# A change to a kernel

A Trainium2 kernel in raw Bass. Each change is traced through the code before it is run; then its result is given, and at the end why.

## The inputs

From the reference program:

~~~python
kernel_name = 'mk_xattn_ffn_d2_seqx_r4_c2a5bc'
~~~

The reference program's inputs, by name, type and shape:

~~~text
x: float32 [2, 1024, 256]
ctx_768: float32 [2, 77, 192]
mask_BxS2_bk0: bool [2, 77]
L0_xattn_ln_x_g: float32 [192]
L0_xattn_ln_x_b: float32 [192]
L0_xattn_ln_l_g: float32 [256]
L0_xattn_ln_l_b: float32 [256]
L0_xattn_qn_g: float32 [64]
L0_xattn_kn_g: float32 [64]
L0_xattn_Wq: float32 [256, 256]
L0_xattn_Wkv: float32 [512, 192]
L0_xattn_Wlkv: float32 [512, 256]
L0_xattn_Wo: float32 [256, 256]
L0_xattn_bo: float32 [256]
L0_ffn_W1: float32 [1024, 256]
L0_ffn_b1: float32 [1024]
L0_ffn_W2: float32 [256, 1024]
L0_ffn_b2: float32 [256]
L0_ffn_scale: float32 []
L1_xattn_Wq: float32 [256, 512]
L1_xattn_Wk: float32 [192, 512]
L1_xattn_Wv: float32 [192, 512]
L1_xattn_Wo: float32 [512, 256]
L1_xattn_bo: float32 [256]
L1_ffn_router_w: float32 [8, 256]
L1_ffn_w1: float32 [8, 256, 1024]
L1_ffn_b1: float32 [8, 1024]
L1_ffn_w2: float32 [8, 1024, 256]
L1_ffn_b2: float32 [8, 256]
~~~

## The kernel

This version passes the check below. Parts that the changes do not touch are left out, as marked.

~~~python
from contextlib import ExitStack
import concourse.bass as bass
from concourse import mybir
F32 = mybir.dt.float32
F32R = mybir.dt.float32r
BF16 = mybir.dt.bfloat16
I32 = mybir.dt.int32
U32 = mybir.dt.uint32
U8 = mybir.dt.uint8
ALU = mybir.AluOpType
ACT = mybir.ActivationFunctionType
AX = mybir.AxisListType
# ... lines 13 to 21 left out
SIZE = {F32: 4, F32R: 4, I32: 4, U32: 4, BF16: 2, U8: 1}
# ... lines 23 to 62 left out
def build(nc, A, out, y_dram):
    with ExitStack() as root:
# ... lines 65 to 67 left out
        bank = [ps[:, i, :] for i in range(8)]
        base = (nc.sbuf_base + 63) // 64 * 64
# ... lines 70 to 81 left out
        R0 = Arena(base)
# ... lines 83 to 106 left out
        gc = RP("gc", [SC, 2, DC])
        ctxT = RP("ctxT", [128, 2, SC + 1])
        qkn = RP("qkn", [128, 8, 4, 2, DH])
        kcn = RP("kcn", [SC, H0, 2, DH])
        qkr = [RP("qkr0", [128, 4, 256])]
        sq = [RP(f"sq{i}", [128, 256]) for i in range(2)]
        ssq = RP("ssq", [128, 3, 2, 16])
        ssc = RP("ssc", [SC, 3, H0])
        kc = RP("kc", [128, 82])
        RA = Arena(RP.at)
        wo_at = RA.at
        wo = [RA(f"wo{i}", [128, 2, D], F32R)[:, :, :] for i in range(2)]
        sqc = Arena(RA.at)("sqc", [SC, 256])
        OT = [[RA(f"OT{j}{i}", [128, D], F32R) for i in range(2)] for j in range(2)]
        qa_at = RA.at
        QA = RA("QA", [128, H0, S], F32R)
        QB = RA("QB", [65, H0, S], F32R)
        KA = RA("KA", [128, H0, NK], F32R)
        va_at = RA.at
        VA = [RA("VA0", [128, 9, H0, 65])]
        KB = RA("KB", [65, H0, NK], F32R)
        VA.append(RA("VA1", [128, 9, H0, 65]))
        gg = RA("gg", [128, 3])
        mrow = RA("mrow", [128, B, 80], U8)
        mcol8 = RA("mcol8", [SC, B], U8)
        mcol = RA("mcol", [SC, B])
        mx = RA("mx", [128, 2, 8], F32R)
        PT = [RA(f"PT{i}", [128, 512]) for i in range(4)]
        on_at = RA.at
        ON = [RA("ON0", [128, 8, D]), Arena(va_at)("ON1", [128, 8, D])]
        stage = Arena(on_at)
        wo_in, wv_in = (stage(n, [128, 2, D])[:, :, :] for n in ("wo_in", "wv_in"))
        wqk_in = stage("wqk_in", [128, 2, 512])[:, :, :]
        row0 = RA("row0", [128, D])
        rec = RA("rec", [128, 8])
        qkr.append(RA("qkr1", [128, 4, 256]))
        HALVES = [(wqk, wqk_in, slice(0, 256)), (wv, wv_in, slice(0, 256)), (wqk, wqk_in, slice(256, 512)), (wo, wo_in, slice(0, 256))]
        s2 = Arena(R0.at)
        w1 = s2("w1", [128, 2, FF])
        lrow = s2("lrow", [128, 16, D], F32R)
        w1e = [s2(f"w1e{i}", [128, 2, FF], F32R) for i in range(2)]
        b1c = s2("b1c", [128, 8])
        scl = s2("scl", [128, 1])
        htmp2 = s2("htmp2", [128, 512])
        assert s2.at <= wo_at
        s2 = Arena(qa_at)
        hT = [[s2(f"hT{j}{i}", [128, 8, 512], F32R) for i in range(2)] for j in range(2)]
        w2 = s2("w2", [128, 8, D])
        w2e = [s2(f"w2e{i}", [128, 8, D], F32R) for i in range(2)]
        htmp = [s2(f"htmp{i}", [128, 512]) for i in range(2)] + [htmp2]
        lsp = s2("lsp", [17, 512])
        rows17 = [t[0:17, :] for t in (tsp[1], lsp)]
        s3 = Arena(R0.at)
        wqT = s3("wqT", [128, 4, D])
        wkv = s3("wkv", [128, 2, 2, 512])
        wo1 = s3("wo1", [128, 4, D])
        cT = s3("cT", [128, 2, B, 80])
        KD = s3("KD", [128, B, 4, 2 * SC])
        sm = s3("sm", [128, 3, 3, 8])
        xf = s3("xf", [128, 2, 512])
        yr = s3("yr", [128, 4, D])
        WK = [s3(f"WK{i}", [128, B, 2, 616], F32R) for i in range(2)]
        assert s3.at <= qa_at
        s3 = Arena(qa_at)
        VW = [s3(f"VW{i}", [128, B, 5, D], F32R) for i in range(2)]
        VD = s3("VD", [128, 4 * 770])
        assert s3.at - 4 * (3080 - 2464) <= qa_at + 32768
        Pb = [s3(f"Pb{i}", [128, 640]) for i in range(3)]
        PT1 = [[s3(f"PTx{i}{j}", [128, 5, 128], F32R) for j in range(2)] for i in range(2)]
        wr_at = nc.sbuf_usable_end // 64 * 64 - 16384
        yr2 = s3("yr2", [128, 4, D])
        xf2 = s3("xf2", [128, 2, 512])
        assert s3.at <= wr_at
        sc_at = wr_at - 15 * 1024
        assert s3.at <= sc_at
        sC = Arena(sc_at)
        sc = sC("sc", [128, NT, NE])
        ss = sC("ss", [128, 2, NT])
        tri = sC("tri", [128, 2, 128], BF16)
        same = sC("same", [128, 128], BF16)
        ones = sC("ones", [128, 128])
        io = sC("io", [128, 128], I32)
        cj = sC("cj", [128, 10], I32)
        slots = sC("slots", [128, 128], BF16)
        vals = sC("vals", [128, NT, NE, 6], BF16)
        gres = sC("gres", [128, 2, 4, NE])
        rep = sC("rep", [128, 8, 8, B, NE])
        scT = sC("scT", [128, 1024])
        assert sC.at <= wr_at
        sW = Arena(wr_at)
        wr = [sW(f"wr{j}", [128, 2048]) for j in range(2)]
        scb = sc[:, :, :].rearrange("p (b t) e -> p b t e", b=B)
        s4 = Arena(R0.at)
        mk = s4("mk", [128, 2, 128])
        mkb = s4("mkb", [128, 3, NT, NE], BF16)
        cnd = s4("cnd", [128, 4], I32)
        cnt = s4("cnt", [128, 1])
        flag = s4("flag", [128, 1], BF16)
        pos = s4("pos", [128, NT, NE])
        place = s4("place", [128, NT, NE])
        blk = s4("blk", [128, NT, NE, 3])
        past = s4("past", [128, NT, NE])
        oh = [s4(f"oh{b}", [128, 8, 128], BF16) for b in range(B)]
        bv = [s4(f"bv{i}", [128, NT, 3, 5], BF16) for i in range(2)]
        idx = s4("idx", [128, NE, 5], U32)
        gate = s4("gate", [128, NE, 5])
        wh1 = [s4(f"wh1{k}", [128, 2048], F32R) for k in range(2)]
        wh2 = [[a(f"wh2{i}{k}", [128, 2048], F32R) for k in range(2)] for i, a in enumerate((s4, Arena(base)))]
        gt = [s4(f"gt{i}", [128, 5, D]) for i in range(2)]
        GT = [[s4(f"GT{i}{j}", [128, 2, 516], F32R) for j in range(2)] for i in range(2)]
        he = [s4(f"he{i}", [128, 8, 516], F32R) for i in range(2)]
        het = [s4(f"het{i}", [128, 516]) for i in range(2)]
        ye = [s4(f"ye{i}", [128, 5, D]) for i in range(2)]
        yT = s4("yT", [128, 2, 516])
        assert s4.at <= sc_at
        def normed_tile(r, i):
            return yr[:, i, :] if r < 3 else yr2[:, 2 * (r - 3) + i, :]
        def turned(r, k, i):
            return xf[:, k, 128 * i:128 * i + 128] if r < 3 else xf2[:, k, 256 * (r - 3) + 128 * i:256 * (r - 3) + 128 * i + 128]
        def turns(r):
            return 2 * r + 2 if r < 3 else r + 4
        yd = y_dram.rearrange("(t p) d -> p t d", p=128)
        od = out.rearrange("(t p) d -> p t d", p=128)
        d_x = [sem(f"d_x{g}") for g in range(4)]
        d_ln = sem("d_ln")
        d_wqk = sem("d_wqk")
        d_wv = sem("d_wv")
        d_ctx = sem("d_ctx")
        d_w = sem("d_w")
        d_rows = sem("d_rows")
        d_mrow = [sem(f"d_mrow{i}") for i in range(4)]
        d_f = sem("d_f")
        d_w2 = sem("d_w2")
        d_lrow = [sem(f"d_lrow{b}") for b in range(B)]
        d_kv = sem("d_kv")
        d_qo = sem("d_qo")
        d_rt = sem("d_rt")
        d_yd = sem("d_yd")
        d_out = sem("d_out")
        d_we = [sem(f"d_we{j}") for j in range(2)]
        d_gat = [[sem(f"d_gat{j}{c}") for c in range(2)] for j in range(2)]
        d_scat = sem("d_scat")
        g_init = sem("g_init")
        g_one = sem("g_one")
        g_st = sem("g_st")
        g_rstd = sem("g_rstd")
        g_row = sem("g_row")
        g_nmr = sem("g_nmr")
        g_wlo = sem("g_wlo")
        g_bo = sem("g_bo")
        g_rq = sem("g_rq")
        g_rc = sem("g_rc")
        g_kcn = sem("g_kcn")
        g_w1e = sem("g_w1e")
        g_hT = sem("g_hT")
        g_w2e = sem("g_w2e")
        g_zero = sem("g_zero")
        g_lz = sem("g_lz")
        g_kz = sem("g_kz")
        g_pb = sem("g_pb")
        g_con = sem("g_con")
        g_vals = sem("g_vals")
        g_gz = sem("g_gz")
        g_wh = sem("g_wh")
        p_xt = sem("p_xt")
        p_cT = sem("p_cT")
        p_kv = sem("p_kv")
        p_qk = sem("p_qk")
        p_v = sem("p_v")
        p_ht = sem("p_ht")
        p_kc = sem("p_kc")
        p_mx = sem("p_mx")
        p_oT = sem("p_oT")
        p_s = sem("p_s")
        p_pv = sem("p_pv")
        p_wo = sem("p_wo")
        p_le = sem("p_le")
        p_h = sem("p_h")
        p_y = sem("p_y")
# ... lines 286 to 312 left out
        v_con = sem("v_con")
# ... lines 314 to 328 left out
        v_rnd = sem("v_rnd")
# ... lines 330 to 372 left out
        def tensor_program(pe):
# ... lines 374 to 847 left out
            for n in range(10):
# ... lines 849 to 851 left out
                if n == 0:
                    pe.wait_ge(v_con, 2)
                pe.matmul(bank[6][:, 0:1], same[:, :], flag[:, :], start=True, stop=True).then_inc(p_sel, 1)
            pe.wait_ge(v_sel, 11)
            pe.wait_ge(g_con, 2)
# ... lines 857 to 987 left out
        def vector_program(v):
            made = {"st": 0}
            def step(op):
                op.then_inc(v_st, 1)
                made["st"] += 1
            def settle():
                v.wait_ge(v_st, made["st"])
            def norm(k, src, n0, n, P=128, twice=False):
# ... lines 996 to 1007 left out
                v.tensor_scalar(rs[0:P, n0:n0 + n], mv[0:P, n0:n0 + n, 1], scale, eps, ALU.mult, ALU.add).then_inc(v_var, 1)
                yield
            def centred(dst, src, i):
                return v.tensor_scalar(dst, src, mv[:, i, 0:1], rs[:, i:i + 1], ALU.subtract, ALU.mult)
# ... lines 1012 to 1039 left out
            def ctx(b):
# ... lines 1041 to 1043 left out
                step(v.tensor_scalar(zc, ctx0[:, b, :], mv[0:SC, 4 * b, 0:1], rs[0:SC, 4 * b:4 * b + 1], ALU.subtract, ALU.mult))
                settle()
                step(v.tensor_tensor(zc, zc, gc[:, 0, :], ALU.mult))
# ... lines 1047 to 1053 left out
                v.tensor_scalar(ssc[:, 1, :], ssc[:, 0, :], 1.0 / DH, 1e-16, ALU.mult, ALU.max).then_inc(v_mc, 1)
# ... lines 1055 to 1059 left out
                v.tensor_tensor(kcn[:, :, 0, :], bank[m][0:SC, 0:256].rearrange("p (h d) -> p h d", h=H0),
                                ssc[:, 2, :].unsqueeze(2).to_broadcast([SC, H0, DH]), ALU.mult).then_inc(v_kcn, 1)
                yield
            def proj(b, p, with_v):
                P = 2 * b + p
                def squares(i):
# ... lines 1066 to 1069 left out
                    v.tensor_scalar(ssq[:, 1, gi, c], ssq[:, 0, gi, c], 1.0 / DH, 1e-16, ALU.mult, ALU.max).then_inc(v_ms, 1)
                def normed(gi):
# ... lines 1072 to 1074 left out
                    v.tensor_tensor(qkn[:, 4 * gi:4 * gi + 4, :, :, :].rearrange("p t h a d -> p (t h) a d"),
                                    qkr[gi][:, :, :].rearrange("p t (h d) -> p (t h) d", d=DH).unsqueeze(2).to_broadcast([128, 16, 2, DH]),
                                    ssq[:, 2, gi, :].unsqueeze(2).unsqueeze(3).to_broadcast([128, 16, 2, DH]),
                                    ALU.mult).then_inc(v_qkn, 1)
# ... lines 1079 to 1090 left out
            def head(b, h, pick):
                H, n = 4 * b + h, 0
                for gi in range(2):
# ... lines 1094 to 1102 left out
                    v.scalar_tensor_tensor(KA[64:128, h, c], bank[m][64:128, :], gg[64:128, 2:3], f(KA[64:128, h, c]),
                                           ALU.mult, ALU.subtract).then_inc(v_ka, 1)
# ... lines 1105 to 1107 left out
                    v.tensor_scalar(kc[:, 80:81], bank[m][:, 0:1], gg[:, 2:3], None, ALU.mult).then_inc(v_kc, 1)
# ... lines 1109 to 1112 left out
                    v.tensor_scalar(kc[:, 0:SC], bank[m][:, 0:SC], gg[:, 2:3], None, ALU.mult).then_inc(v_kx, 1)
# ... lines 1114 to 1139 left out
            def attention(hi):
                b, h = HEADS[hi]
                def on(hf):
# ... lines 1143 to 1149 left out
                    v.tensor_tensor(ON[b][:, 4 * hf:4 * hf + 4, DH * h:DH * h + DH], res[:, :, 0:64],
                                    r_.unsqueeze(2).to_broadcast([128, 4, DH]), ALU.mult).then_inc(v_on, 1)
# ... lines 1152 to 1198 left out
            def w1_lora(b, pick):
                for n in range(4):
# ... lines 1201 to 1210 left out
                    v.scalar_tensor_tensor(tsp[1 - n % 2][:, :], bank[pick(n)], scl[:, 0:1], w1[:, k, 512 * a:512 * a + 512],
                                           ALU.mult, ALU.add).then_inc(v_we, 1)
                    yield
            def w2_lora(b, pairs):
                for k in range(2):
                    yield
                    j = pairs[k][0]
                    for r in range(4):
# ... lines 1219 to 1232 left out
                        op = v.scalar_tensor_tensor(tsp[r // 2][:, hc].rearrange("p (i a) -> p i a", i=4), pin, scl[:, 0:1],
                                                    w2[:, kt, :].rearrange("p (i a) -> p i a", i=4), ALU.mult, ALU.add)
# ... lines 1235 to 1293 left out
            def moments(n0, n):
# ... lines 1295 to 1299 left out
                v.tensor_scalar(nmr[:, n0:n0 + n], mv[:, n0:n0 + n, 0], -1.0, None, ALU.mult)
                v.tensor_scalar(rs[:, n0:n0 + n], mv[:, n0:n0 + n, 1], 1.0, 1e-5, ALU.mult, ALU.add).then_inc(v_var, 1)
# ... lines 1302 to 1316 left out
                v.tensor_tensor(Pb[n % 3][:, 0:616].rearrange("p (u h s) -> p u h s", u=2, h=4), pin,
                                sv.unsqueeze(3).to_broadcast([128, 2, 4, SC]), ALU.subtract).then_inc(v_sub, 1)
            def normed(n):
                v.wait_ge(a_exp, 144 + n + 1)
                step(v.tensor_reduce(sm[:, n % 3, 1, :], Pb[n % 3][:, 0:616].rearrange("p (h s) -> p h s", h=H1), AX.X, ALU.add))
                settle()
                v.reciprocal(sm[:, n % 3, 2, :], sm[:, n % 3, 1, :]).then_inc(v_rec, 1)
            def product(n):
                v.wait_ge(p_pv, 144 + n + 1)
                if n % 4 == 0:
                    v.wait_ge(a_z, n // 4 + 1)
                v.tensor_tensor(x[:, n, :], bank[1 + n % 2][:, 0:256], x[:, n, :], ALU.add).then_inc(v_x1, 1)
                v.wait_ge(v_x1, n + 1)
                step(v.bn_stats(stats[:, n, :], x[:, n, :]))
            def attention1(g):
                if g == 0:
                    scores(0)
                    scores(1)
                    yield
                    normed(0)
                    normed(1)
                    yield
                src = ps[:, 6:8, :].rearrange("p u n -> p (u n)")[:, 0:640].rearrange("p (c n) -> p c n", c=5)
                for t in range(4):
                    n = 4 * g + t
                    if n + 2 < NT:
                        scores(n + 2)
                    yield
                    v.wait_ge(a_pT, n + 1)
                    v.tensor_tensor(PT1[n % 2][1][:, :, :], src, f(PT1[n % 2][0][:, :, :]), ALU.subtract).then_inc(v_pT, 1)
                    yield
                    if n:
                        product(n - 1)
                        yield
                    if n + 2 < NT:
                        normed(n + 2)
                    yield
                if g == 3:
                    product(NT - 1)
            def route_norm(r):
                t0, n = ROUTE[r]
                moments(t0, n)
                yield
                v.wait_ge(g_rstd, NORM["r", r])
                if 0 < r < 3:
                    v.wait_ge(p_rT, 2 * r)
                    v.wait_ge(d_yd, 16 * r)
                for i in range(1, n, 2):
                    op = centred(normed_tile(r, i), x[:, t0 + i, :], t0 + i)
                    if i == n - 1:
                        op.then_inc(v_z, 1)
                    yield
                if n == 2:
                    yield
            def route_pick(r, lb):
                t0, n = ROUTE[r]
                yield from idle(3)
                ts = slice(t0, t0 + n)
                lv = bank[lb][:, 0:8 * n].rearrange("p (t e) -> p t e", t=n)
                ls, s4_ = lg[:, ts, :], sc[:, ts, :]
                wide = ss[:, 0, ts].unsqueeze(2).to_broadcast([128, n, NE])
                v.wait_ge(p_rl, r + 1)
                step(v.tensor_reduce(ss[:, 0, ts], lv, AX.X, ALU.max))
                settle()
                v.tensor_tensor(ls, lv, wide, ALU.subtract).then_inc(v_lg, 1)
                yield
                v.wait_ge(a_el, r + 1)
                step(v.tensor_reduce(ss[:, 1, ts], ls, AX.X, ALU.add))
                settle()
                step(v.reciprocal(ss[:, 0, ts], ss[:, 1, ts]))
                settle()
                v.tensor_tensor(s4_, ls, wide, ALU.mult).then_inc(v_sc, 1)
                v.wait_ge(v_sc, r + 1)
                v.tensor_copy(rep[:, t0 % 8:t0 % 8 + n, :, t0 // 8, :],
                              s4_.unsqueeze(2).to_broadcast([128, n, 8, NE])).then_inc(v_rep, 1)
                yield
            def constants():
                yield
                v.wait_ge(g_con, 3)
                step(v.tensor_scalar(io[:, :], io[:, :], 15, None, ALU.bitwise_and))
                settle()
                step(v.tensor_scalar(same[:, :], io[:, :], 0, None, ALU.is_equal))
                settle()
                v.memset(same[0:16, :], 0.0).then_inc(v_con, 1)
                yield
                v.wait_ge(g_con, 5)
                step(v.tensor_scalar(io[:, 0:10], io[:, 0:10], 4, None, ALU.logical_shift_right))
                settle()
                v.tensor_tensor(cj[:, :], io[:, 0:10], io[:, 10:20], ALU.logical_shift_left).then_inc(v_con, 1)
                yield
            drain(moments_x(0), centre(0), moments_x(1), split(0), centre(1))
            v.wait_ge(d_w, 160)
            v.scalar_tensor_tensor(gg[:, 2:3], gg[:, 0:1], DH ** -0.5, gg[:, 1:2], ALU.mult, ALU.mult)
            step(v.tensor_copy(mcol[:, :], mcol8[:, :]))
            settle()
            v.tensor_scalar(mcol[:, :], mcol[:, :], 1.0, -NEG, ALU.subtract, ALU.mult)
            v.tensor_scalar(mrow[:, :, 0:SC], mrow[:, :, 0:SC], 0, None, ALU.is_equal)
            v.memset(mrow[:, :, SC:80], 1)
            v.memset(kc[:, :], 0.0).then_inc(v_init, 1)
            made["ctx_bank"] = 0
            drain(moments_c(0))
            p_, h_, c_ = proj(0, 0, False), head(0, 0, lambda n: (6, 7, 2, 3, 4)[n]), ctx(0)
            steps(p_, 2)
            drain(split(1))
            steps(c_, 1)
            steps(p_, 6)
            steps(c_, 2)
            steps(p_, 1)
            steps(c_, 1)
            steps(h_, 1)
            steps(p_, 1)
            drain(p_, h_, c_)
            for qt in range(4):
                max_tile(0, qt, 3 * (qt % 2))
            drain(head(0, 1, lambda n: 3 + n % 2))
            made["unit"] = 0
            made["ctx_bank"] = 3
            beside = [spaced(proj(0, 1, False), head(0, 2, side)), both(moments_x(2), spaced(head(0, 3, side)), centre(2), moments_x(3), centre(3), moments_c(1), split(2),
                           spaced(split(3)), spaced(ctx(1))),
                      spaced(proj(1, 0, True), head(1, 0, side)),
                      both(spaced(head(1, 1, side)), idle(5), outputs(0, range(4), side)),
                      spaced(proj(1, 1, False), head(1, 2, side)),
                      both(spaced(head(1, 3, side)), outputs(0, range(4, 8), side)),
                      spaced(lnf(0, side), lnf(1, side)),
                      both(spaced(w1_lora(0, side)), idle(6), outputs(1, range(4), side))]
            for hi in range(8):
                merge(attention(hi), (beside[hi], SIDE_RATE[hi]))
                drain(beside[hi])
            two = lambda n: n % 2
            sd, wl, ln_ = outputs(1, range(4, 8), lambda n: 2 * n), both(idle(4), w2_lora(0, ((3, 4), (0, 1)))), both(idle(1), lnf_moments(2), idle(6), lnf_centre(2))
            merge(ffn1(0), (sd, 1.2), (wl, 1.0), (ln_, 1.0))
            merge(ffn1(1), (sd, 1.2), (wl, 1.0), (ln_, 1.0))
            drain(sd, wl, ln_)
            sd = both(lnf_low(2, two), w1_lora(1, two), lnf(3, two))
            merge(ffn2(0, (5, 6)), (sd, 1.3))
            merge(ffn2(1, (5, 6)), (sd, 1.3))
            drain(sd)
            sd, ns_ = w2_lora(1, ((0, 1), (2, 3))), both(idle(4), norm_n(0), idle(2), norm_n(1))
            merge(ffn1(2), (sd, 0.5), (ns_, 1.0))
            merge(ffn1(3), (sd, 0.5))
            drain(sd)
            q_ = lambda n: (0, 3)[n % 2]
            sd = keys_values(q_)
            merge(ffn2(2, (5, 6)), (sd, 1.0))
            sd, ns_ = both(sd, queries(0, q_)), both(idle(2), norm_n(2))
            vw_ = values_out((1, 2))
            merge(ffn2(3, (5, 6)), (sd, 1.8), (vw_, 0.8), (ns_, 1.0))
            drain(sd, vw_, norm_n(3))
            sd, cs_ = queries(1, q_), constants()
            merge(attention1(0), (sd, 0.6), (cs_, 0.5))
            drain(sd, cs_)
            for g in range(1, 3):
                qs = queries(g + 1, q_)
                rs_ = both(idle(6 if g == 1 else 3), route_norm(g - 1), idle(3 if g == 1 else 6), route_pick(g - 1, 0))
                merge(attention1(g), (qs, 0.6), (rs_, 1.0))
                drain(qs, rs_)
            rs_ = both(idle(3), route_norm(2), idle(8), route_pick(2, 0))
            merge(attention1(3), (rs_, 1.0), (both(idle(12), route_norm(3)), 1.0))
            last_routes(rs_, route_norm(4), route_pick(3, 7), route_pick(4, 6))
            P_, E_, C_, Q_ = (cnd[:, i:i + 1] for i in range(4))
            v.wait_ge(a_scT, 3)
            v.wait_ge(p_repT, 3)
            v.tensor_copy(C_, cj[:, 0:1])
            step(v.memset(P_, 0))
            settle()
            for n in range(10):
                step(v.tensor_scalar(rep[:, :, :, :, :].rearrange("p a r b e -> p (a r b e)"), scT[:, :], C_.bitcast(F32), 0.0,
# ... lines 1484 to 1498 stand in the diff
            def per_expert(ap):
                return ap.rearrange("p (b e) -> p b e", b=B).unsqueeze(2).to_broadcast([128, B, 8, NE])
            need = mk[:, 1, 0:16]
            posf = pos[:, :, :].rearrange("p t e -> p (t e)")
            v.tensor_scalar(mk[:, 0, 0:16], ident[:, 0:16], C_.bitcast(F32), None, ALU.mult).then_inc(v_sel, 1)
            v.wait_ge(p_sel, 10 + 1)
            v.tensor_tensor(bte(mkb[:, 1]), scb, per_expert(bank[6][:, 0:16]), ALU.is_equal).then_inc(v_sel, 1)
            v.tensor_tensor(bte(mkb[:, 0]), scb, per_expert(bank[6][:, 0:16]), ALU.is_gt).then_inc(v_sel, 1)
            v.wait_ge(p_sel, 11 + 2)
            step(v.tensor_scalar(need, bank[4][:, 0:16], -1.0, float(CAP), ALU.mult, ALU.add))
            settle()
            step(v.tensor_tensor(bte(mkb[:, 2]), bank[5][:, 0:128].rearrange("p (b t e) -> p b t e", b=B, e=NE),
                                 per_expert(need), ALU.is_lt))
            settle()
            step(v.tensor_tensor(mkb[:, 2], mkb[:, 2], mkb[:, 1], ALU.mult))
            settle()
            v.tensor_tensor(mkb[:, 2], mkb[:, 2], mkb[:, 0], ALU.add).then_inc(v_sel, 1)
            v.wait_ge(p_sel, 11 + 3)
            step(v.scalar_tensor_tensor(posf, bank[5][:, 0:128], 1.0, mkb[:, 2].rearrange("p t e -> p (t e)"), ALU.add, ALU.mult))
            settle()
            v.tensor_scalar(posf, posf, 1.0, None, ALU.subtract).then_inc(v_sel, 1)
            v.wait_ge(v_sel, 11 + 4)
            v.tensor_scalar(blk[:, :, :, 2], pos[:, :, :], 255.5, None, ALU.is_ge)
            step(v.tensor_scalar(past[:, :, :], pos[:, :, :], 127.5, None, ALU.is_ge))
            settle()
            v.tensor_tensor(blk[:, :, :, 1], past[:, :, :], blk[:, :, :, 2], ALU.subtract)
            v.tensor_scalar(blk[:, :, :, 0], past[:, :, :], -1.0, 1.0, ALU.mult, ALU.add)
            step(v.scalar_tensor_tensor(place[:, :, :], past[:, :, :], -128.0, pos[:, :, :], ALU.mult, ALU.add))
            settle()
            for b in range(B):
                ts = slice(8 * b, 8 * b + 8)
                op = v.scalar_tensor_tensor(place[:, ts, :], blk[:, ts, :, 2], b - 128.0, place[:, ts, :], ALU.mult, ALU.add)
            step(op)
            settle()
            v.wait_ge(g_con, 6)
            v.wait_ge(g_vals, 5)
            def index(ex, after=7):
                if ex >= 2:
                    v.wait_ge(p_ix, 2 * (ex - 2) + 2)
                v.tensor_tensor(bv[ex % 2][:, :, :, :], vals[:, :, ex, 0:5].unsqueeze(2).to_broadcast([128, NT, 3, 5]),
                                blk[:, :, ex, :].unsqueeze(3).to_broadcast([128, NT, 3, 5]), ALU.mult)
                for b in range(B):
                    ts = slice(8 * b, 8 * b + 8)
                    if ex:
                        v.wait_ge(p_ix, 2 * (ex - 1) + b + 1)
                    v.tensor_tensor(oh[b][:, :, :], slots[:, :].unsqueeze(1).to_broadcast([128, 8, 128]),
                                    place[:, ts, ex].unsqueeze(2).to_broadcast([128, 8, 128]), ALU.is_equal).then_inc(v_oh, 1)
                    yield
                yield from idle(after)
                v.wait_ge(p_ix, 2 * ex + 2)
                w_ = bank[2][:, 0:30].rearrange("p (b s v) -> p b s v", b=B, s=3)
                to_i, to_g = (a_[:, ex, 0:4].rearrange("p (b s) -> p b s", b=B) for a_ in (idx, gate))
                with nc.allow_low_precision(reason="small integers"):
                    v.tensor_reduce(to_i, w_[:, :, 0:2, 0:2], AX.X, ALU.add)
                    v.tensor_reduce(idx[0:2, ex, 4:5], w_[0:2, :, 2, 0:2], AX.XY, ALU.add)
                v.tensor_reduce(to_g, w_[:, :, 0:2, 2:5], AX.X, ALU.add)
                v.tensor_reduce(gate[0:2, ex, 4:5], w_[0:2, :, 2, 2:5], AX.XY, ALU.add).then_inc(v_idx, 1)
                yield
            def gathered(ex):
                gT = GT[ex % 2]
                for n in range(4):
                    c, k = divmod(n, 2)
                    w_ = 258 if c == 0 else 256
                    cs = slice(258 * c, 258 * c + w_)
                    v.wait_ge(a_gT, 4 * ex + n + 1)
                    v.tensor_tensor(gT[1][:, k, cs], bank[2 + k][:, 0:w_], f(gT[0][:, k, cs]), ALU.subtract).then_inc(v_gT, 1)
                    yield
            def rows_out(ex, banks):
                if ex >= 2 and banks[0][0] == 6:
                    v.wait_ge(d_scat, 80 * (ex - 1))
                v.wait_ge(v_idx, ex + 1)
                for n, (b_, ss_) in enumerate(banks):
                    v.wait_ge(p_yT, 3 * ex + {6: 1, 7: 2, 0: 3}[b_])
                    for i, s in enumerate(ss_):
                        M = COLS[s][1]
                        v.tensor_scalar(ye[ex % 2][0:M, s, :], bank[b_][0:M, 256 * i:256 * i + 256], gate[0:M, ex, s:s + 1], None,
                                        ALU.mult).then_inc(v_ye, 1)
            drain(index(0), gathered(0))
            second = index(1, 4)
            for _ in range(5):
                next(second)
            for ex in range(NE):
                side_ = both(gathered(ex + 1) if ex + 1 < NE else idle(0), index(ex + 2) if ex + 2 < NE else idle(0))
                for m in range(8):
                    if ex and m == 1:
                        rows_out(ex - 1, ((0, (2, 3)),))
                    if m % 4 == 3:
                        v.wait_ge(a_g, 32 + 8 * ex + m + 1)
                        step(v.tensor_copy(he[0][:, m, :], het[m % 2][:, :]))
                        settle()
                    else:
                        v.wait_ge(a_he, 6 * ex + (1, 2, 3, 0, 4, 5, 6, 0)[m])
                    v.tensor_tensor(he[1][:, m, :], het[m % 2][:, :], f(he[0][:, m, :]), ALU.subtract).then_inc(v_he, 1)
                    next(second, None)
                for n_ in range(4):
                    next(side_, None)
                    next(side_, None)
                    if n_ == 0 and ex + 1 < NE:
                        v.wait_ge(a_wh, 2 + 6 * ex + 1)
                        v.tensor_tensor(wh1[1][:, 0:1024], wr[0][:, 0:1024], f(wh1[0][:, 0:1024]), ALU.subtract).then_inc(v_wh, 1)
                    if n_ == 2:
                        rows_out(ex, ((6, (0, 1)), (7, (4,))))
                    next(side_, None)
                    next(side_, None)
                drain(side_)
                if ex + 1 < NE:
                    w2n, c = wh2[(ex + 1) % 2], slice(1024, 2048)
                    v.wait_ge(a_wh, 2 + 6 * ex + 6)
                    v.tensor_tensor(w2n[1][:, c], wr[1][:, c], f(w2n[0][:, c]), ALU.subtract).then_inc(v_wh, 1)
            rows_out(NE - 1, ((0, (2, 3)),))
        def scalar_program(a):
            made = {"unit": 0}
            def side(n):
                return (3, 7 if made["unit"] < 9 else 6)[n % 2]
            def copy(dst, src, scale=1.0):
                return a.activation(dst, src, ACT.Copy, scale=scale)
            def ln(g, pick):
                for k in range(2):
# ... lines 1617 to 1976 left out
        def gpsimd_program(g_):
            made = {"st": 0}
            def step(op):
                op.then_inc(g_st, 1)
                made["st"] += 1
            def settle():
                g_.wait_ge(g_st, made["st"])
# ... lines 1984 to 1992 left out
                                 row2[:, :].unsqueeze(1).to_broadcast([128, 4, D]), ALU.add).then_inc(g_row, 1)
            def root_q(P, i):
                gi, c = i // 2, slice(8 * (i % 2), 8 * (i % 2) + 8)
                g_.wait_ge(v_ms, 8 * P + 2 * i + 2)
                g_.tensor_tensor(ssq[:, 2, gi, c], ssq[:, 1, gi, c], half[:, 0:8], ALU.pow).then_inc(g_rq, 1)
            def proj(P):
                for i in range(4):
                    root_q(P, i)
            def root_c(b):
                g_.wait_ge(v_mc, b + 1)
                g_.tensor_tensor(ssc[:, 2, :], ssc[:, 1, :], half[0:SC, 0:4], ALU.pow).then_inc(g_rc, 1)
            def twice_kc(b):
                g_.wait_ge(v_kcn, b + 1)
                if b:
                    g_.wait_ge(p_kc, 4)
                g_.tensor_copy(kcn[:, :, 1, :], kcn[:, :, 0, :]).then_inc(g_kcn, 1)
            def lnf(g):
                if g != 2:
                    factors(("lnf", g), 4 * g, 4)
                g_.wait_ge(v_z, 4 + g + 1)
                add_row(g)
            def w1_lora(b):
                for n in range(4):
                    k, c = n // 2, slice(512 * (n % 2), 512 * (n % 2) + 512)
                    g_.wait_ge(a_we, 4 * b + n + 1)
                    g_.tensor_tensor(w1e[1][:, k, c], tsp[1 - n % 2][:, :], f(w1e[0][:, k, c]), ALU.subtract).then_inc(g_w1e, 1)
            def w2_lora(b):
                for k in range(2):
                    yield
                    for r in (1, 3):
                        w_ = slice(2 * r + k - 2, 2 * r + k + 1, 2)
                        g_.wait_ge(a_w2e, 4 * b + 2 * k + r // 2 + 1)
                        g_.tensor_tensor(w2e[1][:, w_, :], tsp[r // 2][:, :].rearrange("p (r n) -> p r n", r=2), f(w2e[0][:, w_, :]),
                                         ALU.subtract).then_inc(g_w2e, 1)
                        yield
            def ffn1(g):
                H = hT[g % 2]
                for m in range(8):
                    if m % 2:
                        if m in ROUND_V[g]:
                            g_.wait_ge(v_hh, rounded(True, g, m))
                        else:
                            g_.wait_ge(a_hT, rounded(False, g, m))
                        g_.tensor_tensor(H[1][:, m, :], htmp[m % 3][:, :], f(H[0][:, m, :]), ALU.subtract).then_inc(g_hT, 1)
                    yield
            def both_factors(k, n0, n):
                factors(k, n0, n)
                g_.wait_ge(g_rstd, NORM[k])
                g_.tensor_tensor(nmr[:, n0:n0 + n], nmr[:, n0:n0 + n], rs[:, n0:n0 + n], ALU.mult).then_inc(g_nmr, 1)
            def norm_n(g):
                both_factors(("n", g), 4 * g, 4)
                yield
            def normed(n):
                pbh = Pb[n % 3][:, 0:616].rearrange("p (h s) -> p h s", h=H1)
                g_.wait_ge(v_rec, n + 1)
                g_.tensor_tensor(pbh, pbh, sm[:, n % 3, 2, :].unsqueeze(2).to_broadcast([128, H1, SC]), ALU.mult).then_inc(g_pb, 1)
            def attention1(g):
                if g == 0:
                    yield
                    normed(0)
                    normed(1)
                    yield
                for t in range(4):
                    n = 4 * g + t
                    yield
                    yield
                    if n:
                        yield
                    if n + 2 < NT:
                        normed(n + 2)
                    yield
            def constants():
                step(g_.memset(tri[:, :, :], 1.0))
                settle()
                g_.affine_select(out=tri[:, 0, :], in_=tri[:, 0, :], compare_op=ALU.is_ge, fill=0.0, base=-1, pattern=[[1, 128]],
                                 channel_multiplier=-1).then_inc(g_con, 1)
                g_.memset(ones[:, :], 1.0).then_inc(g_con, 1)
                yield
                g_.iota(io[:, :], [[1, 128]], base=128, channel_multiplier=-1).then_inc(g_con, 1)
                yield
                g_.wait_ge(v_con, 1)
                g_.iota(io[:, 0:10], [[0, 10]], base=0, channel_multiplier=1).then_inc(g_con, 1)
                g_.iota(io[:, 10:20], [[-3, 10]], base=27, channel_multiplier=0).then_inc(g_con, 1)
                yield
                g_.wait_ge(v_con, 2)
                step(g_.iota(io[:, :], [[1, 128]], base=0, channel_multiplier=0))
                settle()
                g_.tensor_copy(slots[:, :], io[:, :]).then_inc(g_con, 1)
                g_.wait_ge(g_con, 6)
                step(g_.iota(io[:, :], [[128, NT], [0, NE]], base=0, channel_multiplier=0))
                settle()
                step(g_.tensor_copy(vals[:, :, :, 0].rearrange("p t e -> p (t e)"), io[:, :]))
                settle()
                step(g_.iota(io[:, :], [[0, 128]], base=0, channel_multiplier=1))
                settle()
                step(g_.tensor_copy(vals[:, :, :, 1].rearrange("p t e -> p (t e)"), io[:, :]))
            def route_norm(r):
                both_factors(("r", r), *ROUTE[r])
                yield from idle(3)
            def route_pick(r):
                t0, n = ROUTE[r]
                yield from idle(4)
                ts = slice(t0, t0 + n)
                s4_, g0, g1 = sc[:, ts, :], gres[:, 0, 0:n], gres[:, 1, 0:n]
                g_.wait_ge(v_sc, r + 1)
                step(g_.tensor_copy(vals[:, ts, :, 2], s4_))
                settle()
                step(g_.tensor_tensor(g0, s4_, vals[:, ts, :, 2], ALU.subtract))
                settle()
                step(g_.tensor_copy(vals[:, ts, :, 3], g0))
                settle()
                step(g_.tensor_tensor(g1, g0, vals[:, ts, :, 3], ALU.subtract))
                settle()
                g_.tensor_copy(vals[:, ts, :, 4], g1).then_inc(g_vals, 1)
                yield
            def gather(ex):
                g_.wait_ge(v_idx, ex + 1)
                for c, ss_ in ((0, (0, 1, 4)), (1, (2, 3))):
                    for s in ss_:
                        M = COLS[s][1]
                        g_.indirect_dma_start(gt[ex % 2][0:M, s, :], None, y_dram,
                                              bass.IndirectOffsetOnAxis(ap=idx[0:M, ex, s:s + 1], axis=0)).then_inc(d_gat[ex % 2][c], 16)
            g_.memset(one[:, SC:128], 0.0).then_inc(g_one, 1)
            g_.wait_ge(g_one, 1)
            g_.memset(one[:, 0:SC], 1.0).then_inc(g_one, 1)
            g_.wait_ge(g_one, 2)
            g_.memset(ident[:, :], 0.0).then_inc(g_init, 1)
            g_.wait_ge(g_init, 1)
            g_.affine_select(out=ident[:, :], in_=ident[:, :], compare_op=ALU.not_equal, fill=1.0, base=0, pattern=[[-1, 128]],
                             channel_multiplier=1).then_inc(g_init, 1)
            g_.memset(half[:, :], -0.5).then_inc(g_init, 1)
            g_.wait_ge(g_init, 3)
            g_.memset(f(KB[64:65, :, :]), -1.0).then_inc(g_init, 1)
            g_.wait_ge(g_init, 4)
            for va in VA:
                g_.memset(va[:, :, :, 64:65], 1.0).then_inc(g_init, 1)
            g_.wait_ge(g_init, 3)
            def lower_weights(i):
                w_, w_in, c = HALVES[i]
                g_.wait_ge(a_whi, i + 1)
                g_.tensor_tensor(w_[1][:, :, c], w_in[:, :, c], f(w_[0][:, :, c]), ALU.subtract).then_inc(g_wlo, 1)
            factors(("ln", 0), 0, 4)
            g_.wait_ge(v_z, 1)
            lower_weights(0)
            factors(("ln", 1), 4, 4)
            factors(("ctx", 0), 0, 1, SC)
            for i in range(3):
                root_q(0, i)
            root_c(0)
            root_q(0, 3)
            twice_kc(0)
            g_.wait_ge(v_ka, 2)
            lower_weights(1)
            lower_weights(2)
            lower_weights(3)
            proj(1)
            for g in (2, 3):
                factors(("ln", g), 4 * g, 4)
            factors(("ctx", 1), 4, 1, SC)
            root_c(1)
            twice_kc(1)
            proj(2)
            g_.wait_ge(d_w, 160)
            g_.wait_ge(v_qkn, 6)
            add_bias(0)
            add_bias(1)
            proj(3)
            g_.wait_ge(v_qkn, 8)
            add_bias(2)
            add_bias(3)
            g_.wait_ge(p_qk, 32)
            g_.wait_ge(v_kcn, 2)
# ... lines 2165 to 2219 left out
            for j, w_ in enumerate((wh1, wh2[0])):
                for i in range(4):
                    c = slice(512 * i, 512 * i + 512)
                    g_.wait_ge(v_rnd, 4 * j + i + 1)
# ... lines 2224 to 2415 left out
~~~

## The check

Each version is built for the chip and then run in the instruction-level simulator with its race detector on. The run must end, and the outputs must be finite and agree with the reference within bounds. A version can fail by a data race, a semaphore race, a deadlock, NaN or inf, wrong values, a read of memory that it has not written, or a refusal by the build. The simulator fills memory that was never written with NaN and refuses most reads of bytes that still belong to an earlier tile. The race detector takes semaphore waits and drains, with what follows from them, as order. Queue order serves between TensorE's matmuls and transposes, except in the row-tile case below; on another engine it does not order a compute instruction's write after an earlier compute instruction's read, whatever the distance. It also counts as data races, when nothing orders them, two engines on one PSUM bank and 32-partition quadrant, reads included; two matmuls from different row tiles of one tiling mode into one bank and quadrant; and two Pool instructions in which different Q7 cores both read or both write the same 16 partitions, the cores being counted from each operand's start partition. A wait on an engine's compute instruction covers its earlier compute instructions. Most reads of SBUF or PSUM bytes last written under another tensor's name are refused, padding included.

## Change 1, to the kernel above

~~~diff
--- before.py
+++ after.py
@@ -187,6 +187,7 @@
         ones = sC("ones", [128, 128])
         io = sC("io", [128, 128], I32)
         cj = sC("cj", [128, 10], I32)
+        dj = sC("dj", [128, 10], I32)
         slots = sC("slots", [128, 128], BF16)
         vals = sC("vals", [128, NT, NE, 6], BF16)
         gres = sC("gres", [128, 2, 4, NE])
@@ -199,7 +200,7 @@
         s4 = Arena(R0.at)
         mk = s4("mk", [128, 2, 128])
         mkb = s4("mkb", [128, 3, NT, NE], BF16)
-        cnd = s4("cnd", [128, 4], I32)
+        cnd = s4("cnd", [128, 2], I32)
         cnt = s4("cnt", [128, 1])
         flag = s4("flag", [128, 1], BF16)
         pos = s4("pos", [128, NT, NE])
@@ -1397,12 +1398,18 @@
                 settle()
                 step(v.tensor_scalar(same[:, :], io[:, :], 0, None, ALU.is_equal))
                 settle()
-                v.memset(same[0:16, :], 0.0).then_inc(v_con, 1)
-                yield
-                v.wait_ge(g_con, 5)
+                v.tensor_scalar(same[0:16, :], same[0:16, :], float(1 << 23), None, ALU.mult).then_inc(v_con, 1)
+                yield
+                v.wait_ge(g_con, 7)
                 step(v.tensor_scalar(io[:, 0:10], io[:, 0:10], 4, None, ALU.logical_shift_right))
                 settle()
-                v.tensor_tensor(cj[:, :], io[:, 0:10], io[:, 10:20], ALU.logical_shift_left).then_inc(v_con, 1)
+                step(v.tensor_tensor(cj[:, :], io[:, 0:10], io[:, 10:20], ALU.logical_shift_left))
+                settle()
+                v.tensor_tensor(dj[:, 0:9], cj[:, 0:9], cj[:, 1:10], ALU.bitwise_xor)
+                v.tensor_copy(dj[:, 9:10], cj[:, 9:10])
+                step(v.tensor_tensor(io[:, 20:23], io[:, 20:23], io[:, 23:26], ALU.logical_shift_left))
+                settle()
+                v.tensor_tensor(dj[:, 7:10], dj[:, 7:10], io[:, 20:23], ALU.bitwise_xor).then_inc(v_con, 1)
                 yield
             drain(moments_x(0), centre(0), moments_x(1), split(0), centre(1))
             v.wait_ge(d_w, 160)
@@ -1473,26 +1480,21 @@
             rs_ = both(idle(3), route_norm(2), idle(8), route_pick(2, 0))
             merge(attention1(3), (rs_, 1.0), (both(idle(12), route_norm(3)), 1.0))
             last_routes(rs_, route_norm(4), route_pick(3, 7), route_pick(4, 6))
-            P_, E_, C_, Q_ = (cnd[:, i:i + 1] for i in range(4))
+            C_, Q_ = (cnd[:, i:i + 1] for i in range(2))
             v.wait_ge(a_scT, 3)
             v.wait_ge(p_repT, 3)
-            v.tensor_copy(C_, cj[:, 0:1])
-            step(v.memset(P_, 0))
+            step(v.tensor_copy(C_, cj[:, 0:1]))
             settle()
             for n in range(10):
                 step(v.tensor_scalar(rep[:, :, :, :, :].rearrange("p a r b e -> p (a r b e)"), scT[:, :], C_.bitcast(F32), 0.0,
                                      ALU.is_ge, ALU.add, accum_out=cnt[:, :]))
                 settle()
                 v.tensor_scalar(flag[:, :], cnt[:, :], CAP - 0.5, None, ALU.is_ge).then_inc(v_sel, 1)
-                if n:
-                    step(v.tensor_tensor(P_, P_, E_, ALU.bitwise_or))
-                    settle()
-                if n < 9:
-                    v.tensor_tensor(Q_, P_, cj[:, n + 1:n + 2], ALU.bitwise_or)
+                step(v.tensor_tensor(Q_, C_, dj[:, n:n + 1], ALU.bitwise_xor))
+                settle()
                 v.wait_ge(p_sel, n + 1)
-                step(v.tensor_scalar(E_, bank[6][:, 0:1], float(1 << (27 - 3 * n)), None, ALU.mult))
-                settle()
-                v.tensor_tensor(C_, Q_ if n < 9 else P_, E_, ALU.bitwise_or).then_inc(v_rnd, 1)
+                v.scalar_tensor_tensor(C_, bank[6][:, 0:1].bitcast(I32), 27 - 3 * n, Q_, ALU.logical_shift_left,
+                                       ALU.bitwise_xor).then_inc(v_rnd, 1)
                 v.wait_ge(v_rnd, n + 1)
             def bte(ap):
                 return ap.rearrange("p (b t) e -> p b t e", b=B)
@@ -1530,7 +1532,7 @@
                 op = v.scalar_tensor_tensor(place[:, ts, :], blk[:, ts, :, 2], b - 128.0, place[:, ts, :], ALU.mult, ALU.add)
             step(op)
             settle()
-            v.wait_ge(g_con, 6)
+            v.wait_ge(g_con, 8)
             v.wait_ge(g_vals, 5)
             def index(ex, after=7):
                 if ex >= 2:
@@ -2073,12 +2075,14 @@
                 g_.wait_ge(v_con, 1)
                 g_.iota(io[:, 0:10], [[0, 10]], base=0, channel_multiplier=1).then_inc(g_con, 1)
                 g_.iota(io[:, 10:20], [[-3, 10]], base=27, channel_multiplier=0).then_inc(g_con, 1)
+                g_.iota(io[:, 20:23], [[0, 3]], base=0x4B, channel_multiplier=0).then_inc(g_con, 1)
+                g_.iota(io[:, 23:26], [[-3, 3]], base=30, channel_multiplier=0).then_inc(g_con, 1)
                 yield
                 g_.wait_ge(v_con, 2)
                 step(g_.iota(io[:, :], [[1, 128]], base=0, channel_multiplier=0))
                 settle()
                 g_.tensor_copy(slots[:, :], io[:, :]).then_inc(g_con, 1)
-                g_.wait_ge(g_con, 6)
+                g_.wait_ge(g_con, 8)
                 step(g_.iota(io[:, :], [[128, NT], [0, NE]], base=0, channel_multiplier=0))
                 settle()
                 step(g_.tensor_copy(vals[:, :, :, 0].rearrange("p t e -> p (t e)"), io[:, :]))
~~~

### Trace

1. Hunks in order.
   - Hunk 1 adds `dj` [128,10] I32 in the `sC` arena after `cj`.
   - Hunk 2 shrinks `cnd` from 4 to 2 columns.
   - Hunk 3 scales `same[0:16]` by 2^23 instead of zeroing it, waits `g_con` 7 instead of 5, and builds `dj` from `cj` and `io[:, 20:26]`.
   - Hunk 4 rewrites the ten-trip search with `C_`, `Q_`, `dj` and a shift of the PSUM bits of `bank[6]`.
   - Hunk 5 raises the Vector wait on `g_con` from 6 to 8.
   - Hunk 6 adds two Pool iotas with increments and raises Pool's own wait to 8.

2. Space for `dj`. Sizes in `sC`, with NT=16, NE=8, B=2: 512+128+512+256+512+512+40+256+1536+256+4096+4096 = 12712 bytes. Adding 40 gives 12752 against 15·1024 = 15360. Even with every tile rounded up by 63 bytes, 13 tiles add under 820. The assertion `sC.at <= wr_at` holds. An odd multiple of 8 bytes still leaves every later tile aligned to its element size.

3. Shrinking `cnd` moves later `s4` tiles down by at most 8 bytes, depending on the rounding in `Arena`, which is left out. Is a removed column still named? `P_` and `E_` occur only inside the rewritten loop in the printed lines, and the later search code uses `C_` alone.

4. `g_con` count by hand: tri 1, ones 2, iota 3, then the four column iotas 4, 5, 6, 7, then slots 8. Vector's first wait stays 3, its second is 7, and both slots waits are 8. PE's printed `pe.wait_ge(g_con, 2)` concerns `ones` and keeps its meaning. All increments come from Pool. Other waits, if any, stand in lines left out.

5. Could the two waits deadlock? Pool needs `v_con` 1 before its four iotas, and Vector gives that at the `same` multiply, which needs only `g_con` 3. Vector then needs 7, which Pool reaches before its next wait, `v_con` 2. No cycle.

6. Accesses to `io`. Pool writes `io[:, 20:26]` after `v_con` 1; Vector's whole-tile reads for `same` were settled before that. Vector reads columns 20:26 after `g_con` 7, so both new iotas have finished. Pool overwrites `io` after `v_con` 2, whose increment now sits on the last Vector reader, `dj[:, 7:10], dj[:, 7:10], io[:, 20:23]`. The earlier `cj` read is settled. Both iotas start at partition 0, so each Q7 core keeps to its own 16 partitions.

7. Are the `dj` writes ordered with their read? The xor into columns 0:9 and the copy into 9:10 carry no increment. The io shift follows them with `step`, then `settle()`; a wait on it covers the earlier ones. The final xor is therefore ordered, and all ten columns are written before it. In the search, `step(v.tensor_copy(C_, cj[:, 0:1]))` plus `settle()` covers that final xor too. That closes the missing-increment suspicion.

8. Is `same` exact and ready? The in-place multiply reads zeros and ones after a settle; 2^23 is a power of two, which BF16 holds. PE waits `v_con` 2 at n = 0, after the multiply.

9. What does bank 6 hold? `same[p, j]` is non-zero when j−p is a multiple of 16, so each output partition sums eight flags: the flag of r = 0 times 2^23, plus the flags of r = 1..7. All partial sums are integers below 2^24, exact in FP32. With r = 0's flag set, the value is 2^23 + d, bits 0x4B000000 + d, d in 0..7.
   Is that flag always set? At n = 0 its threshold is bits 0, i.e. 0.0, and every softmax score is at least 0, so all 1024 tokens count. Later its threshold is the accepted prefix, which was accepted because its count reached `CAP`, or is the preceding prefix if d = 0. The invariant holds.

10. Trips. Write P for the accepted prefix; `C_` = P xor cj[n] on entry.
    - n = 0: `Q_` = cj[0]^cj[0]^cj[1] = cj[1]. The shift is 27; bits 24 and up of 0x4B000000 leave the word, d<<27 remains. `C_` = (d<<27)^cj[1], as required.
    - n = 6: shift 9, the lowest header bit goes to 33, out. No correction needed in dj[6].
    - n = 7: shift 6 leaves 0x4B<<30, truncated. dj[7] carries `io[:, 20]` = 0x4B<<30.
    - n = 8: shift 3 leaves 0x4B<<27; the iota from base 30, step −3, gives 27.
    - n = 9: shift 0 leaves 0x4B<<24, third value 24. dj[9] = cj[9]^0x4B<<24, so `C_` becomes P^d without a candidate.
    The three constants match, and digits occupy disjoint bits, so xor equals the former or.

11. Number formats. `tensor_copy` of cj[9] moves values up to 7, and of cj[0] three significant bits: both would be exact even through FP32. The Trainium skill's scalar-operand page says bit-vector ops pass raw bits and shifts are exact on the 32-bit lane, so the overflowing shifts simply lose high bits.

12. Is the fused instruction legal? `bank[6][:, 0:1].bitcast(I32)` is the only PSUM input, 4-byte aligned; `Q_` and `C_` are in SBUF, I32. Both operators are bit-vector ones. The immediate `27 - 3 * n` is an integer. The skill says an immediate is a raw 32-bit pattern in this mode; how the builder encodes it for `scalar_tensor_tensor` is not printed. The passing kernel prints integer immediates of bit-vector ops only on `tensor_scalar` (15 and 4), so a small doubt remains: encoded as a float, the shift would saturate and give zeros.

13. Order in the loop. `C_` read by the compare is settled. `Q_` is stepped and settled before it is read; its previous reader was waited for through `v_rnd`. `C_` is overwritten after both readers settle. The flag is rewritten at trip n+1 after `p_sel` n+1, so PE has read it. Vector reads bank 6 after `p_sel`, and the next `v_sel` increment comes after that read; PE's wait for it stands in lines left out. `v_rnd` still gets ten increments, so Pool's waits 4j+i+1, up to 8, remain met.

14. Weighing. Counts, constants, space and orders agree, and the radix search gives the same threshold bits as before. The riskiest new access is the shifted PSUM read, ordered by `v.wait_ge(p_sel, n + 1)`; its immediate's encoding is the main residue, and would show as wrong values. The forecast is that it passes.

Verdict before the run: it passes the check (chance of passing: 80 in 100).

### Result

The version passed the check.

## Why change 1 passed

A near version produced NaN or inf:

~~~text
NonfiniteError: cnd_172 has 16 nan elements, 12.5%
~~~

From that version to this one (the hunks that bear on the fault; 4 others are left out):

~~~diff
--- before.py
+++ after.py
@@ -188,4 +188,5 @@
         io = sC("io", [128, 128], I32)
         cj = sC("cj", [128, 10], I32)
+        dj = sC("dj", [128, 10], I32)
         slots = sC("slots", [128, 128], BF16)
         vals = sC("vals", [128, NT, NE, 6], BF16)
@@ -1398,10 +1399,16 @@
                 step(v.tensor_scalar(same[:, :], io[:, :], 0, None, ALU.is_equal))
                 settle()
-                v.memset(same[0:16, :], 0.0).then_inc(v_con, 1)
-                yield
-                v.wait_ge(g_con, 5)
+                v.tensor_scalar(same[0:16, :], same[0:16, :], float(1 << 23), None, ALU.mult).then_inc(v_con, 1)
+                yield
+                v.wait_ge(g_con, 7)
                 step(v.tensor_scalar(io[:, 0:10], io[:, 0:10], 4, None, ALU.logical_shift_right))
                 settle()
-                v.tensor_tensor(cj[:, :], io[:, 0:10], io[:, 10:20], ALU.logical_shift_left).then_inc(v_con, 1)
+                step(v.tensor_tensor(cj[:, :], io[:, 0:10], io[:, 10:20], ALU.logical_shift_left))
+                settle()
+                v.tensor_tensor(dj[:, 0:9], cj[:, 0:9], cj[:, 1:10], ALU.bitwise_xor)
+                v.tensor_copy(dj[:, 9:10], cj[:, 9:10])
+                step(v.tensor_tensor(io[:, 20:23], io[:, 20:23], io[:, 23:26], ALU.logical_shift_left))
+                settle()
+                v.tensor_tensor(dj[:, 7:10], dj[:, 7:10], io[:, 20:23], ALU.bitwise_xor).then_inc(v_con, 1)
                 yield
             drain(moments_x(0), centre(0), moments_x(1), split(0), centre(1))
@@ -1485,5 +1491,5 @@
                 settle()
                 v.tensor_scalar(flag[:, :], cnt[:, :], CAP - 0.5, None, ALU.is_ge).then_inc(v_sel, 1)
-                step(v.tensor_tensor(Q_, C_, cj[:, n:n + 1], ALU.bitwise_xor))
+                step(v.tensor_tensor(Q_, C_, dj[:, n:n + 1], ALU.bitwise_xor))
                 settle()
                 v.wait_ge(p_sel, n + 1)
@@ -2070,4 +2076,6 @@
                 g_.iota(io[:, 0:10], [[0, 10]], base=0, channel_multiplier=1).then_inc(g_con, 1)
                 g_.iota(io[:, 10:20], [[-3, 10]], base=27, channel_multiplier=0).then_inc(g_con, 1)
+                g_.iota(io[:, 20:23], [[0, 3]], base=0x4B, channel_multiplier=0).then_inc(g_con, 1)
+                g_.iota(io[:, 23:26], [[-3, 3]], base=30, channel_multiplier=0).then_inc(g_con, 1)
                 yield
                 g_.wait_ge(v_con, 2)
~~~

The riskiest place is shifting the FP32 bits of `bank[6]` in place of an integer digit. `v.tensor_scalar(same[0:16, :], same[0:16, :], float(1 << 23), None, ALU.mult)` makes the sum 2^23 + d, so d stands in the low bits below 0x4B000000. The left shift drops the header, except at shifts 6, 3 and 0. There `dj[:, 7:10]`, xored with 0x4B shifted by 30, 27 and 24, cancels it. The rest of `dj` swaps the old candidate for the next one.

The near version has `v.memset(same[0:16, :], 0.0)` and xors `cj[:, n:n + 1]`. Its bank holds the float d itself. If all seven flags are set, 7.0 is 0x40E00000, which shifts to 0 through n = 5, then to 0xC0000000 at n = 6 and 0x38000000 at n = 7. `C_` meanwhile gathers the `cj` terms. On r = 7 partitions it ends trip 7 as 0xFFFFFFC0, a NaN. Those are 16 of 128 elements, the 12.5% of `cnd_172`. That all flags are set is likely: the thresholds are tiny or negative. The rule comes from the code and the FP32 format; the Trainium skill's scalar-operand page adds that bit-vector mode passes raw bits.

The trace in hindsight. The forecast was right. Steps 9 and 10 decided it: the header 0x4B000000 + d, and the three constants that cancel what survives.

Step 12 is false in "the shift would saturate and give zeros": as floats, 27 down to 3 have patterns far above 32, but the last trip's immediate 0 encodes as pattern 0, a shift by 0. The simulator's pass settles the doubt about the immediate there; a run on a chip is not run.

Step 9 also needs `CAP` to be at most 1024 for its first trip, and its value is not printed. Step 13 left PE's wait before its next write of bank 6 to left-out lines, and step 3 the rounding in `Arena`. Step 3's "only inside the rewritten loop" is not exact: the old assignment of the four columns and `step(v.memset(P_, 0))` stand before the loop, though the hunk rewrites them too. The sums in steps 2, 4 and 10 recount correctly.

To carry over. When a change shifts the raw FP32 bits of a PSUM sum as an integer, check for every shift amount which header bits stay in the word and which constant cancels them, and that each trip swaps in its next candidate.
